# A change to a kernel

A Trainium2 kernel in raw Bass. Each change is traced through the code before it is run; then its result is given, and at the end why.

## The inputs

The reference program's inputs, by name, type and shape:

~~~text
x: float32 [16, 512, 1024]
ctx_2048: float32 [16, 512, 1024]
L0_xattn_ssm_kernel: float32 [64, 1024]
L0_xattn_D: float32 [64]
L0_ffn_router_w: float32 [1024, 32]
L0_ffn_router_bias: float32 [32]
L0_ffn_w_gate: float32 [32, 1024, 512]
L0_ffn_w_up: float32 [32, 1024, 512]
L0_ffn_w_down: float32 [32, 512, 1024]
L0_ffn_sw_gate: float32 [1024, 1024]
L0_ffn_sw_up: float32 [1024, 1024]
L0_ffn_sw_down: float32 [1024, 1024]
~~~

## The kernel

This version passes the check below. Parts that the changes do not touch are left out, as marked.

~~~python
import concourse.bass as bass
from concourse import mybir
from contextlib import ExitStack
F32 = mybir.dt.float32
F32R = mybir.dt.float32r
I32 = mybir.dt.int32
ALU = mybir.AluOpType
ACT = mybir.ActivationFunctionType
AXX = mybir.AxisListType.X
P = 128
B, CH, L = 16, 512, 1024
HD = 8
HEADS = CH // HD
PAIRS = HD * (HD + 1) // 2
LB = L // P
LAGS = HD // 2
XC = HD + LAGS - 1
# ... lines 18 to 24 stand in the diff
EPS = 1e-5
E, EG, GSZ, TKG, K = 32, 8, 4, 4, 8
I, SI = 512, 1024
SCALE = 2.5
RB = 8
LIST = NTOK
LROWS = LIST // P
EXPERT_TILES = NTOK * K // P + E
SH0 = EXPERT_TILES
SH1 = SH0 + NTILE
TILES = SH1 + NTILE
TCOLS = -(-TILES // P)
NE = E + SI // I
GU, DN = 4, 2
UNITS = GU + DN
C_ID, C_TRI, C_ONE = 0, 128, 256
# ... lines 41 to 46 left out
F_EXPERT, F_FIRST, F_ROW = range(3)
# ... lines 48 to 65 left out
        self.sem, self.n = sem, 0
# ... lines 67 to 73 left out
class Step:
    def __init__(self, block, u):
        self.block, self.u = block, u
    def n(self, k):
        return 8 * self.block + (self.u - k)
    def half(self, k):
        return 4 * self.block + (self.u - k) // 2
    def slot(self, k):
        return (self.u - k) % 2
    def on(self, k):
        return not isinstance(self.block, int) or 0 <= self.n(k) < 64
    def past(self, k):
        return self.n(k) if not isinstance(self.block, int) else min(max(self.n(k), 0), 64)
NORM, INS, KVS, CONV, TAIL, OUT, ROUTE = 0, 1, 1, 2, 3, 3, 4
LOOPED = (2, 8)
BLOCKS = 9
STEPS = 68
def walk(eng, step, chain=None):
    for block in range(LOOPED[0]):
        for u in range(8):
            step(Step(block, u))
    with eng.Fori(0, LOOPED[1] - LOOPED[0]) as turn:
        block = turn + LOOPED[0]
        if chain:
            chain.restart(eng)
        for u in range(8):
            step(Step(block, u))
    if chain:
        chain.restart(eng)
    for block in range(LOOPED[1], BLOCKS):
        for u in range(8):
            if 8 * block + u < STEPS:
                step(Step(block, u))
def wait(eng, sem, value):
    if not isinstance(value, int) or value > 0:
        eng.wait_ge(sem, value)
def settle(pool, turns):
    pool.sem_inc(turns, 1)
def list_tile(pool, lists, toki, place, t, listed):
    for k in range(K):
# ... lines 114 to 116 left out
def load_weights(sp, raw, w_ld, gate, up, down, before_unit):
# ... lines 118 to 123 left out
    for q in range(DN):
        before_unit(GU + q)
        sp.dma_start(raw[:, L // P + 2 * q:L // P + 2 * q + 2, :],
# ... lines 127 to 131 left out
def head_rows(t, head):
    v = t.rearrange("b (h c) l -> h c b l", c=HD)
    return v[bass.ds(head, 1)].rearrange("o c b l -> (o c) b l")
def mix_and_route(nc, A, keep):
# ... lines 136 to 138 left out
    with es:
        def sb(name, shape, dt=F32):
            return es.enter_context(nc.sbuf_tensor(name, shape, dt))
        def sem(name):
            return es.enter_context(nc.semaphore(name))
        kT = [sb(f"kT{i}", [P, LB, XC * B]) for i in range(2)]
        qT = [sb(f"qT{i}", [P, LB, XC * B]) for i in range(2)]
        kv = [sb(f"kv{i}", [P, 2, COLS]) for i in range(2)]
        khi = [sb(f"khi{i}", [P, LB, COLS], F32R) for i in range(2)]
# ... lines 148 to 156 stand in the diff
        rws = sb("rws", [P, LB, E])
        biasb = sb("biasb", [P, E])
        junk = sb("junk", [P, L])
        mv_in = sb("mv_in", [P, 2])
        sd_in = sb("sd_in", [P, 3])
        mv_out = sb("mv_out", [P, 2])
        sd_out = sb("sd_out", [P, 3])
        lg = sb("lg", [P, RB, E])
# ... lines 165 to 169 left out
        wn = sb("wn", [P, RB, E])
        key = sb("key", [P, RB, E])
        runs = sb("runs", [P, RB + 1, E])
# ... lines 173 to 191 stand in the diff
            return bass.AP(tensor=v.tensor, offset=v.offset, ap=[list(v.ap[0])] + dims)
        yps = [es.enter_context(nc.psum_tensor(f"yps{i}", [P, 2, 512], F32)) for i in range(2)]
        y4 = es.enter_context(nc.psum_tensor("y4", [P, LB, HALF], F32))
        ps = es.enter_context(nc.psum_tensor("ps", [P, 2 * 512], F32))
        pss = es.enter_context(nc.psum_tensor("pss", [P, 512], F32))
# ... lines 197 to 203 stand in the diff
        mean_out, var_out, sqrt_out = sem("mean_out"), sem("var_out"), sem("sqrt_out")
        scale_in, normed, scale_out, normed2 = (sem("scale_in"), sem("normed"), sem("scale_out"),
                                                sem("normed2"))
        kv_built, kv_high, kv_low = sem("kv_built"), sem("kv_high"), sem("kv_low")
        xin_mm, q_copied = sem("xin_mm"), sem("q_copied")
        y_mm, y4_mm, y_used, y4_used = sem("y_mm"), sem("y4_mm"), sem("y_used"), sem("y4_used")
        reduced = sem("reduced")
        out_mm, out_added = sem("out_mm"), sem("out_added")
        x2T_mm, x2T_copied = sem("x2T_mm"), sem("x2T_copied")
        lg_mm, lg_copied, scored = sem("lg_mm"), sem("lg_copied"), sem("scored")
        chose, rank_mm, rank_used = sem("chose"), sem("rank_mm"), sem("rank_used")
        placed, listed, place_free = sem("placed"), sem("listed"), sem("place_free")
        dve_seq, pool_turns = sem("dve_seq"), sem("pool_turns")
        block = es.enter_context(nc.Block())
        @block.sync
        def _(sp):
            sp.dma_start(kp[:, P - 1:P - 1 + L], kern).then_inc(setup_ld, 16)
            sp.dma_start(sd_in[0:HEADS, 0:1], dvec.rearrange("(h o) -> h o", o=1)).then_inc(setup_ld, 16)
# ... lines 222 to 226 left out
            sp.dma_start(lists[0:E * LIST, :].rearrange("(p n) o -> p (n o)", p=P), zero_i)\
# ... lines 228 to 231 left out
            sp.dma_start(kph, kp_hi.bitcast(F32)).then_inc(kpad_st, 16)
            sp.wait_ge(kp_low, 1)
            sp.dma_start(kpl, kp_lo.bitcast(F32)).then_inc(kpad_st, 16)
# ... lines 235 to 240 stand in the diff
                        sp.wait_ge(kpad_st, 32)
                    wait(sp, y_mm, GROUPS * (n - 1))
                    sp.dma_start(thi[i][:, :].bitcast(F32), kernel_blocks(kph, n)).then_inc(t_ld[i], 16)
                    sp.dma_start(tlo[i][:, :].bitcast(F32), kernel_blocks(kpl, n)).then_inc(t_ld[i], 16)
                if s.on(NORM):
                    n, i = s.n(NORM), s.slot(NORM)
                    wait(sp, kv_built, GROUPS * (n - 1))
                    sp.dma_start(kT[i][:, :, :], ctx[bass.ds(n, 1)].rearrange("o p m c -> (o p) m c"))\
                        .then_inc(k_ld[i], 16)
# ... lines 250 to 258 stand in the diff
                    sp.dma_start(xnd[bass.ds(s.n(OUT) * P, P), :], xn2[s.slot(OUT)][:, :])\
                        .then_inc(xn_st[s.slot(OUT)], 16)
            walk(sp, step)
            sp.wait_ge(x2_st, 16 * NTILE)
            for i in range(2):
                sp.wait_ge(xn_st[i], 16 * NTILE // 2)
        @block.gpsimd
        def _(pool):
            def pair_products(s, q):
# ... lines 268 to 270 left out
                if q == 0:
                    pool.wait_ge(k_ld[s.slot(KVS)], 16 * (s.half(KVS) + 1))
                wait(pool, kv_low, GROUPS * n + q - 1)
                row = XC * B
                pool.tensor_tensor(kv[q % 2][:, :, 0:MAIN].rearrange("p r (d c) -> p r d c", d=LAGS),
                                   view(kk, 2 * q, 0, [[row, 2], [0, LAGS], [1, P]]),
                                   view(kk, 2 * q, 0, [[row, 2], [B, LAGS], [1, P]]), ALU.mult)
                pool.tensor_tensor(kv[q % 2][:, :, MAIN:COLS],
                                   kk[:, 2 * q:2 * q + 2, 0:HALF], kk[:, 2 * q:2 * q + 2, HALF:2 * HALF],
                                   ALU.mult).then_inc(kv_built, 1)
            def kv_lower(s, q):
# ... lines 282 to 284 left out
                pool.wait_ge(kv_high, GROUPS * n + q + 1)
                pool.tensor_tensor(klo[i][:, 2 * q:2 * q + 2, :], kv[q % 2][:, :, :],
                                   khi[i][:, 2 * q:2 * q + 2, :].bitcast(F32), ALU.subtract).then_inc(kv_low, 1)
            def step(s):
                pair_products(s, 0)
                pair_products(s, 1)
                kv_lower(s, 0)
                pair_products(s, 2)
                kv_lower(s, 1)
# ... lines 294 to 303 stand in the diff
                for t in tiles:
                    list_tile(pool, lists, toki, place, t, listed)
                if RB - 1 in tiles:
                    pool.wait_ge(listed, 16 * RB * K * (r + 1))
                    pool.sem_inc(place_free, 1)
            pool.sem_inc(place_free, 1)
# ... lines 310 to 316 stand in the diff
                if not s.on(KVS):
                    return
                n, i = s.n(KVS), s.slot(KVS)
                act.wait_ge(kv_built, GROUPS * n + q + 1)
                wait(act, y_mm, GROUPS * (n - 1))
                act.activation(khi[i][:, 2 * q:2 * q + 2, :], kv[q % 2][:, :, :], ACT.Copy).then_inc(kv_high, 1)
            def copy_queries(s):
                n, q = s.n(INS), qT[s.slot(INS)]
                act.wait_ge(xin_mm, n + 1)
                wait(act, y_used, GROUPS * (n - 1))
                v = ps[:, :].rearrange("p (m t) -> p m t", m=LB)
                act.activation(q[:, :, 0:P], v, ACT.Copy)
                act.activation(q[:, :, P:XC * B], v[:, :, 0:XC * B - P], ACT.Copy).then_inc(q_copied, 1)
            def statistics(src, mv, sd, n, mean, var, root):
                act.activation(junk[:, :], src[:, :], ACT.Copy, scale=-1.0 / L, accum_out=mv[:, 0:1]).then_inc(mean, 1)
                act.wait_ge(mean, n + 1)
                act.activation(junk[:, :], src[:, :], ACT.Square, bias=mv[:, 0:1], accum_out=mv[:, 1:2])\
                    .then_inc(var, 1)
                act.wait_ge(var, n + 1)
                act.activation(sd[:, 0:1], mv[:, 1:2], ACT.Sqrt, scale=1.0 / L,
                               bias=con[:, C_EPS:C_EPS + 1]).then_inc(root, 1)
            def step(s):
                kv_higher(s, 0)
                if s.on(INS):
                    copy_queries(s)
# ... lines 342 to 354 stand in the diff
                    n = s.n(OUT)
                    act.wait_ge(out_added, n + 1)
# ... lines 357 to 375 stand in the diff
            act.wait_ge(kp_ready, 1)
            act.activation(kp_hi, kp, ACT.Copy).then_inc(kp_high, 1)
            act.wait_ge(setup_ld, 80)
            act.wait_ge(kpad_st, 32)
            walk(act, step)
        @block.vector
        def _(dve):
# ... lines 383 to 385 left out
            def scale_and_shift(sd, mv):
                link(dve.reciprocal(sd[:, 1:2], sd[:, 0:1]))
                return dve.tensor_tensor(sd[:, 2:3], mv[:, 0:1], sd[:, 1:2], ALU.mult)
# ... lines 389 to 457 stand in the diff
                two = sb_[:, :, :].rearrange("p t (g a c) -> p (t g) a c", a=2, c=2)
                dve.tensor_tensor(pm[:, :, 0:2], two[:, :, :, 0], two[:, :, :, 1], ALU.max)
                link(dve.tensor_tensor(pm[:, :, 2:4], two[:, :, :, 0], two[:, :, :, 1], ALU.min))
                g = gs[:, :, :].rearrange("p t g -> p (t g)")
                gb = gsel[:, :, :].rearrange("p t g -> p (t g)")
                dve.tensor_tensor(g, pm[:, :, 0], pm[:, :, 1], ALU.max)
                dve.tensor_tensor(gb, pm[:, :, 0], pm[:, :, 1], ALU.min)
                link(dve.tensor_tensor(pm[:, :, 2], pm[:, :, 2], pm[:, :, 3], ALU.max))
                link(dve.tensor_tensor(gb, gb, pm[:, :, 2], ALU.max))
                link(dve.tensor_tensor(g, g, gb, ALU.add))
                other = gs[:, :, :].rearrange("p t (o g) -> p t o g", o=1).to_broadcast([P, RB, EG, EG])
                own = gs[:, :, :].rearrange("p t (g o) -> p t g o", o=1).to_broadcast([P, RB, EG, EG])
                dve.tensor_tensor(cmp8[:, 0], other, own, ALU.is_gt)
                link(dve.tensor_tensor(cmp8[:, 1], other, own, ALU.is_equal))
                before = con[:, C_GT:C_GT + EG * EG].rearrange("p (o g h) -> p o g h", o=1, g=EG)\
                    .to_broadcast([P, RB, EG, EG])
                link(dve.tensor_tensor(cmp8[:, 1], cmp8[:, 1], before, ALU.mult))
                link(dve.tensor_tensor(cmp8[:, 0], cmp8[:, 0], cmp8[:, 1], ALU.add))
                link(dve.tensor_reduce(gsel[:, :, :], cmp8[:, 0], AXX, ALU.add))
                link(dve.tensor_scalar(gsel[:, :, :], gsel[:, :, :], float(TKG), None, ALU.is_lt))
                link(dve.tensor_tensor(msk[:, :, :].rearrange("p t (g c) -> p (t g) c", c=GSZ),
                                       sb_[:, :, :].rearrange("p t (g c) -> p (t g) c", c=GSZ),
# ... lines 480 to 485 stand in the diff
                for t in range(RB):
                    last = dve.match_replace(rep[:, t, :], top[:, t, :], msk[:, t, :], -3e38)
                link(last)
                dve.tensor_tensor(chosen[:, :, :], rep[:, :, :], msk[:, :, :], ALU.not_equal)\
                    .then_inc(chose, 1)
                dve.wait_ge(chose, r + 1)
                link(dve.tensor_tensor(wn[:, :, :], sc[:, :, :], chosen[:, :, :], ALU.mult))
                link(dve.tensor_reduce(ws[:, :], wn[:, :, :], AXX, ALU.add))
                link(dve.reciprocal(ws[:, :], ws[:, :]))
                link(dve.tensor_tensor(wn[:, :, :], wn[:, :, :],
                                       ws[:, :].rearrange("p (t o) -> p t o", o=1).to_broadcast([P, RB, E]),
                                       ALU.mult))
                link(dve.tensor_scalar(wn[:, :, :], wn[:, :, :], SCALE, None, ALU.mult))
            def count(r):
                dve.wait_ge(rank_mm, r + 1)
                total = pss[:, RB * E:2 * RB * E].rearrange("p (t e) -> p t e", e=E)
                link(dve.tensor_copy(runs[:, 0, :], cnt[:, :]))
                for t in range(RB):
                    link(dve.tensor_tensor(runs[:, t + 1, :], runs[:, t, :], total[:, t, :], ALU.add))
                dve.tensor_copy(cnt[:, :], runs[:, RB, :])
                link(dve.tensor_tensor(key[:, :, :], runs[:, 0:RB, :],
                                       pss[:, 0:RB * E].rearrange("p (t e) -> p t e", e=E), ALU.add))
                dve.tensor_tensor(key[:, :, :], key[:, :, :],
                                  con[:, C_EB:C_EB + E].rearrange("p (o e) -> p o e", o=1)
                                  .to_broadcast([P, RB, E]), ALU.add).then_inc(rank_used, 1)
                dve.wait_ge(rank_used, r + 2)
            def assign(r):
                link(dve.scalar_tensor_tensor(out=key[:, :, :], in0=key[:, :, :], scalar=1.0,
                                              in1=chosen[:, :, :], op0=ALU.add, op1=ALU.mult))
                for t in range(RB):
                    last = dve.max(top[:, t, :], key[:, t, :])
                link(last)
                link(dve.tensor_tensor(wide, key[:, :, :].rearrange("p t (o e) -> p t o e", o=1)
                                       .to_broadcast([P, RB, K, E]),
                                       top[:, :, :].rearrange("p t (k o) -> p t k o", o=1)
                                       .to_broadcast([P, RB, K, E]), ALU.is_equal))
                link(dve.tensor_tensor(wide, wide, wn[:, :, :].rearrange("p t (o e) -> p t o e", o=1)
                                       .to_broadcast([P, RB, K, E]), ALU.mult))
                dve.tensor_reduce(wpick[:, bass.ds(r * RB, RB), :], wide, AXX, ALU.add)
                link(dve.tensor_scalar(vslot[:, bass.ds(r * RB, RB), :], top[:, :, :], -1.0, None, ALU.add))
                dve.wait_ge(place_free, r + 1)
                link(dve.tensor_scalar(place[:, :, :], top[:, :, :], -1.0, None, ALU.add))
                link(dve.tensor_copy(toki[:, :], tokf[:, :]))
                dve.tensor_scalar(tokf[:, :], tokf[:, :], float(RB * P), None, ALU.add)\
                    .then_inc(placed, 1)
# ... lines 531 to 536 stand in the diff
            link(dve.tensor_copy(tokf[:, :], con[:, C_TOK:C_TOK + RB]))
            dve.tensor_tensor(kp[:, P - 1:P], kp[:, P - 1:P], sd_in[0:HEADS, 0:1], ALU.add)\
                .then_inc(kp_ready, 1)
            dve.wait_ge(kp_high, 1)
            dve.tensor_tensor(kp_lo, kp, kp_hi.bitcast(F32), ALU.subtract).then_inc(kp_low, 1)
# ... lines 542 to 556 stand in the diff
                n, sl = s.n(CONV), s.slot(CONV)
                if g == 0:
                    pe.wait_ge(t_ld[sl], 32 * (s.half(CONV) + 1))
                pe.wait_ge(kv_low, GROUPS * n + g + 1)
                wait(pe, y_used, GROUPS * n + g - 1)
                passes = ((thi, khi), (thi, klo), (tlo, khi))
                for lb in (2 * g, 2 * g + 1):
                    for d in range(lb + 1):
                        c = slice(d * P, (d + 1) * P)
                        for i, (tt, kk) in enumerate(passes):
                            last = pe.matmul(yps[g % 2][:, lb % 2, :], tt[sl][:, c], kk[sl][:, lb - d, 0:MAIN],
                                             start=(d == 0 and i == 0), stop=(d == lb and i == 2))
                last.then_inc(y_mm, 1)
            def conv_opposite(s):
                if not s.on(CONV):
# ... lines 572 to 578 stand in the diff
                    for i, (tt, kk) in enumerate(passes):
                        last = pe.matmul(y4[:, d:LB, :], tt[sl][:, c], kk[sl][:, 0:LB - d, MAIN:COLS],
                                         start=(d == 0 and i == 0), stop=(d == LB - 1 and i == 2))
                last.then_inc(y4_mm, 1)
            def step(s):
# ... lines 584 to 619 stand in the diff
                wait(pe, lg_copied, s.past(ROUTE) + int(s.on(ROUTE)))
                m = chosen[:, :, :].rearrange("p t e -> p (t e)")
                pe.matmul(pss[:, 0:RB * E], con[:, C_TRI:C_TRI + P], m, start=True, stop=True)
                pe.matmul(pss[:, RB * E:2 * RB * E], con[:, C_ONE:C_ONE + P], m, start=True, stop=True)\
# ... lines 624 to 626 left out
            ranks(Step(BLOCKS, 0), NTILE // RB - 1)
def routes(s, u, since=2):
    return s.u == u and (not isinstance(s.block, int) or since <= s.block)
def plan(nc, A, keep):
    es = ExitStack()
    with es:
        def sb(name, shape, dt=F32):
            return es.enter_context(nc.sbuf_tensor(name, shape, dt))
        con, vslot, cnt, table = (keep[k] for k in ("con", "vslot", "cnt", "table"))
        orow = keep["orow"]
        fields = sb("fields", [P, TCOLS * P, OFIELDS], I32)
        over = sb("over", [P, EXPERT_TILES])
        rows = sb("rows", [P, EXPERT_TILES])
        nti = sb("nti", [P, E], I32)
# ... lines 641 to 643 left out
        spot = sb("spot", [P, NTILE * K])
        part = sb("part", [P, NTILE * K])
        past = sb("past", [P, TCOLS, NE - 1])
        pastn = sb("pastn", [P, TCOLS, NE - 1])
        ex = sb("ex", [P, TCOLS])
        at = sb("at", [P, TCOLS])
# ... lines 650 to 652 left out
        tab = sb("tab", [P, TCOLS, FIELDS], I32)
        otab = sb("otab", [P, TCOLS, OFIELDS], I32)
# ... lines 655 to 659 left out
        block = es.enter_context(nc.Block())
        @block.gpsimd
        def _(pool):
            for t in range(RB):
                list_tile(pool, A["lists"], keep["toki"], keep["place"], t, last_listed)
            pool.wait_ge(last_listed, 16 * RB * K)
        @block.sync
# ... lines 667 to 679 left out
        @block.vector
        def _(dve):
# ... lines 682 to 684 left out
            link(dve.tensor_scalar(nti[:, :], cnt[:, :], float(P - 1), None, ALU.add))
            link(dve.tensor_scalar(nti[:, :], nti[:, :], P.bit_length() - 1, None, ALU.logical_shift_right))
            link(dve.tensor_scalar(nt[:, 0:E], nti[:, :], 1.0, None, ALU.max))
            link(dve.tensor_tensor_scan(tend[:, 0:E], con[:, C_ONE:C_ONE + E], nt[:, 0:E], 0.0,
                                        ALU.mult, ALU.add))
# ... lines 690 to 716 left out
            dve.tensor_tensor(tab[:, :, F_ROW], rowf[:, :], at[:, :], ALU.add).then_inc(tab_ready, 1)
# ... lines 718 to 729 left out
class Tile:
# ... lines 731 to 735 left out
    def n(self, k=0):
        return self.first + self.u + k + 2 * self.turn
    def slot(self, k=0):
        return (self.first + self.u + k) % 2
    def half(self, k=0):
        return (self.first + self.u + k) // 2 + self.turn
    def on(self, k=0):
        return not self.fixed or 0 <= self.n(k) < TILES
# ... lines 744 to 766 left out
def feed_forward(nc, A, keep):
# ... lines 768 to 770 left out
    with es:
        def sb(name, shape, dt=F32):
            return es.enter_context(nc.sbuf_tensor(name, shape, dt))
        def sem(name):
            return es.enter_context(nc.semaphore(name))
# ... lines 776 to 778 left out
        ident = con[:, C_ID:C_ID + P]
        KX, KH = L // P, I // P
# ... lines 781 to 792 left out
        gps = es.enter_context(nc.psum_tensor("gps", [P, 512], F32))
        ups = es.enter_context(nc.psum_tensor("ups", [P, 512], F32))
        xps = es.enter_context(nc.psum_tensor("xps", [P, 1024], F32))
        hps = es.enter_context(nc.psum_tensor("hps", [P, 512], F32))
        yps = es.enter_context(nc.psum_tensor("yps", [P, 1024], F32))
        hi_gu, lo_gu, hi_dn, lo_dn = sem("hi_gu"), sem("lo_gu"), sem("hi_dn"), sem("lo_dn")
        idx_ld = [sem(f"idx_ld{i}") for i in range(2)]
        x_ld = [sem(f"xg_ld{i}") for i in range(2)]
# ... lines 801 to 803 left out
        pick_ld = [sem(f"pick_ld{k}") for k in range(K // 2)]
# ... lines 805 to 810 left out
        block = es.enter_context(nc.Block())
# ... lines 812 to 816 left out
        def _(sp):
# ... lines 818 to 839 left out
            for i in range(2):
                sp.wait_ge(half_st[i], 16 * NTILE // 2)
# ... lines 842 to 847 left out
        def _(pool):
            def load_list(t, slot, turns):
                row = entry(pool, t, F_ROW, (E + 1) * LROWS - 1)
                wait(pool, x_ld[slot], 16 * turns)
                pool.dma_start(idx[slot][:, :], lists[bass.ds(row * P, P), :]).then_inc(idx_ld[slot], 16)
            def gather(t, slot, turns):
                wait(pool, xT_mm, t - 1 if not isinstance(t, int) else max(t - 1, 0))
                pool.wait_ge(idx_ld[slot], 16 * (turns + 1))
                settle(pool, pool_turns)
                pool.indirect_dma_start(out=xg[slot][:, :], out_offset=None, in_=xnd,
                                        in_offset=bass.IndirectOffsetOnAxis(ap=idx[slot][:, 0:1], axis=0))\
                    .then_inc(x_ld[slot], 16)
            def fetch_picks(m, slot, half):
                if not isinstance(m, int) or m > 0:
                    pool.wait_ge(pick_used, K // 2 * (m - 1) + 1)
# ... lines 863 to 866 left out
                for k in range(K // 2):
                    if not isinstance(m, int) or m > 0:
                        pool.wait_ge(pick_used, K // 2 * (m - 1) + k + 1)
# ... lines 870 to 882 left out
            def store(c, i):
                wait(pool, y_st[i], 16 * c.half(-1))
# ... lines 885 to 889 left out
                pool.indirect_dma_start(out=yd, in_=yrow[i][:, :], in_offset=None,
                                        out_offset=bass.IndirectOffsetOnAxis(ap=yidx[i][:, 0:1], axis=0),
                                        bounds_check=NTOK * K - 1, oob_is_err=False).then_inc(y_st[i], 16)
# ... lines 893 to 902 left out
        def _(act):
# ... lines 904 to 908 left out
            def split_dn(e):
                for q in range(DN):
                    act.wait_ge(w_ld[GU + q], 16 * (e + 1))
                    act.activation(whi[:, KX + 2 * q:KX + 2 * q + 2, :], raw[:, KX + 2 * q:KX + 2 * q + 2, :],
                                   ACT.Copy).then_inc(hi_dn, 1)
            def x_high(t):
                act.wait_ge(xT_mm, t + 1)
                act.activation(xhi[:, :, :].rearrange("p k t -> p (k t)"), xps[:, :], ACT.Copy).then_inc(x_hi, 1)
            def tile(c):
                t = c.n()
                store_sum(c)
                if c.on():
                    act.wait_ge(gu_mm, t + 1)
                    wait(act, hT_mm, t)
# ... lines 923 to 928 left out
                if c.on(-1) and c.part(-1) is None:
                    act.wait_ge(down_mm, t)
                    wait(act, y_st[c.slot(-1)], 16 * c.half(-1))
                    act.activation(yrow[c.slot(-1)][:, 0:512], yps[:, 0:512], ACT.Copy).then_inc(y_act, 1)
                if c.on():
                    act.wait_ge(hT_mm, t + 1)
                    act.activation(hhi[:, :, :].rearrange("p k t -> p (k t)"), hps[:, :], ACT.Copy).then_inc(h_hi, 1)
# ... lines 936 to 942 left out
            def store_sum(c):
                half = c.part(-2)
# ... lines 945 to 951 left out
                act.dma_start(head_rows(out, n), yrow[i][:, :]).then_inc(out_st[i], 16)
# ... lines 953 to 956 left out
            for i in range(2):
                act.wait_ge(out_st[i], 16 * NTILE // 2)
        @block.vector
        def _(dve):
# ... lines 961 to 976 left out
            def add_picks(m, i, turns, half):
                dve.wait_ge(acc_ld[i], 16 * (turns + 1))
                for k in range(K // 2):
                    dve.wait_ge(pick_ld[k], 16 * (m + 1))
                    at = K // 2 * half + k
                    dve.scalar_tensor_tensor(
                        out=yrow[i][:, :], in0=picked[k][:, :],
                        scalar=wpick[:, bass.ds(m - half * NTILE, 1), at:at + 1].rearrange("p o k -> p (o k)"),
                        in1=yrow[i][:, :], op0=ALU.mult, op1=ALU.add).then_inc(pick_used, 1)
                    dve.wait_ge(pick_used, K // 2 * m + k + 1)
            def tile(c):
                t = c.n()
                if c.on():
                    dve.wait_ge(silu_done, t + 1)
                    dve.tensor_tensor(hb[:, :], hb[:, :], ups[:, :], ALU.mult).then_inc(h_done, 1)
# ... lines 992 to 997 left out
                if c.part(-1) is not None:
                    add_picks(c.n(-1 - SH0), i, c.half(-1 - SH0), c.part(-1))
                    dve.wait_ge(down_mm, t)
                    dve.tensor_tensor(yrow[i][:, :], yrow[i][:, :], yps[:, :], ALU.add).then_inc(y_dve, 1)
                elif c.on(-1):
                    dve.wait_ge(down_mm, t)
                    wait(dve, y_st[i], 16 * c.half(-1))
                    dve.tensor_copy(yrow[i][:, 512:1024], yps[:, 512:1024]).then_inc(y_dve, 1)
# ... lines 1006 to 1018 left out
        def _(pe):
# ... lines 1020 to 1026 left out
            def transpose_rows(t, slot, turns):
                pe.wait_ge(x_ld[slot], 16 * (turns + 1))
                for m in range(KX):
                    last = pe.transpose(xps[:, m * P:(m + 1) * P], xg[slot][:, m * P:(m + 1) * P], ident)
                last.then_inc(xT_mm, 1)
            def tile(c):
                t = c.n()
                if c.on():
                    e = expert(pe, t)
                    pe.wait_ge(x_lo, t + 1)
                    wait(pe, h_done, t)
                    for m in range(KX):
                        if m % 2 == 0:
                            pe.wait_ge(lo_gu, GU * e + m // 2 + 1)
                        last = three(xhi[:, m, :], xlo[:, m, :], m, (gps[:, :], ups[:, :]),
                                     m == 0, m == KX - 1)
                    last.then_inc(gu_mm, 1)
                if c.on(1):
                    transpose_rows(c.n(1), c.slot(1), c.half(1))
                if c.on(-1):
                    e = expert(pe, c.n(-1))
                    pe.wait_ge(h_lo, t)
                    if c.part(-2) is None:
                        wait(pe, y_act, c.n(-1))
                    wait(pe, y_dve, c.n(-1))
                    for m in range(KH):
                        if m % 2 == 0:
                            pe.wait_ge(lo_dn, DN * e + m // 2 + 1)
                        last = three(hhi[:, m, :], hlo[:, m, :], KX + m,
                                     (yps[:, 0:512], yps[:, 512:1024]), m == 0, m == KH - 1)
                    last.then_inc(down_mm, 1)
                if c.on():
                    pe.wait_ge(h_done, t + 1)
                    for m in range(KH):
                        last = pe.transpose(hps[:, m * P:(m + 1) * P], hb[:, m * P:(m + 1) * P], ident)
                    last.then_inc(hT_mm, 1)
            transpose_rows(0, 0, 0)
            walk_tiles(pe, tile)
def program(nc, x, ctx, kern, dvec, rw, bias, w_gate, w_up, w_down, sw_gate, sw_up, sw_down,
# ... lines 1066 to 1077 left out
    with ExitStack() as es:
        def sb(name, shape, dt=F32):
            return es.enter_context(nc.sbuf_tensor(name, shape, dt))
# ... lines 1081 to 1112 left out
~~~

## The check

Each version is built for the chip and then run in the instruction-level simulator with its race detector on. The run must end, and the outputs must be finite and agree with the reference within bounds. A version can fail by a data race, a semaphore race, a deadlock, NaN or inf, wrong values, a read of memory that it has not written, or a refusal by the build. The simulator fills memory that was never written with NaN and refuses most reads of bytes that still belong to an earlier tile.

## Change 1, to the kernel above

~~~diff
--- before.py
+++ after.py
@@ -18,7 +18,9 @@
 MAIN = LAGS * HD * B
 HALF = HD // 2 * B
 COLS = PAIRS * B
-SLOTS = HD * HD * B
+PLANE = 2 * HD * B
+ROWS = HD // 2 + 1
+SLOTS = ROWS * PLANE
 GROUPS = LB // 2
 NTOK = B * CH
 NTILE = NTOK // P
@@ -148,9 +150,9 @@
         klo = [sb(f"klo{i}", [P, LB, COLS], F32R) for i in range(2)]
         thi = [sb(f"thi{i}", [P, L], F32R) for i in range(2)]
         tlo = [sb(f"tlo{i}", [P, L], F32R) for i in range(2)]
-        prod = sb("prod", [P, LB // 2, HD * HD * B])
+        prod = [sb(f"prod{i}", [P, 2, SLOTS]) for i in range(2)]
         osb = [sb(f"osb{i}", [P, LB, P]) for i in range(2)]
-        xin = sb("xin", [P, L])
+        xin = [sb(f"xin{i}", [P, L]) for i in range(2)]
         xres = sb("xres", [P, L])
         xn2 = [sb(f"xn2{i}", [P, L]) for i in range(2)]
         x2T = sb("x2T", [P, LB, P])
@@ -173,19 +175,19 @@
         pm = sb("pm", [P, RB * EG, 4])
         gs = sb("gs", [P, RB, EG])
         gsel = sb("gsel", [P, RB, EG])
+        wide4 = sb("wide", [P, RB, K, E])
         top = sb("top", [P, RB, K])
         ws = sb("ws", [P, RB])
         tokf = sb("tokf", [P, RB])
         con, vslot, wpick, cnt = keep["con"], keep["vslot"], keep["wpick"], keep["cnt"]
         toki, place = keep["toki"], keep["place"]
         ident = con[:, C_ID:C_ID + P]
-        kp = prod[0:HEADS, 0:2, :].rearrange("p a b -> p (a b)")[:, 0:P + L]
+        kp = kv[0][0:HEADS, :, :].rearrange("p a b -> p (a b)")
         kp_hi = khi[0][0:HEADS, 0:2, :].rearrange("p a b -> p (a b)")
         kp_lo = klo[0][0:HEADS, 0:2, :].rearrange("p a b -> p (a b)")
-        zero_i = prod[:, 2:4, :].rearrange("p a b -> p (a b)").bitcast(I32)
-        wide = prod[:, 0:2, :].rearrange("p a (k e) -> p (a k e)", e=E)\
-            .rearrange("p (t k e) -> p t k e", t=RB, k=K)
-        cmp8 = prod[:, 0:1, :].rearrange("p a b -> p (a b)")\
+        wide = wide4[:, :, :, :]
+        zero_i = wide4[:, :, :, :].rearrange("p t k e -> p (t k e)").bitcast(I32)
+        cmp8 = wide4[:, 0:RB // 2].rearrange("p t k e -> p (t k e)")\
             .rearrange("p (s t g h) -> p s t g h", s=2, t=RB, g=EG)
         def view(t, block, at, dims):
             v = t[:, block, at:at + 1]
@@ -197,7 +199,7 @@
         setup_ld, kp_zero, kp_ready = sem("setup_ld"), sem("kp_zero"), sem("kp_ready")
         kp_high, kp_low = sem("kp_high"), sem("kp_low")
         kpad_st, lists_st = sem("kpad_st"), sem("lists_st")
-        x_ld, r_ld = sem("x_ld"), sem("r_ld")
+        x_ld, r_ld = [sem(f"x_ld{i}") for i in range(2)], sem("r_ld")
         k_ld, t_ld = [sem(f"k_ld{i}") for i in range(2)], [sem(f"t_ld{i}") for i in range(2)]
         x2_st, xn_st = sem("x2_st"), [sem(f"xn_st{i}") for i in range(2)]
         mean_in, var_in, sqrt_in = sem("mean_in"), sem("var_in"), sem("sqrt_in")
@@ -235,6 +237,10 @@
             def kernel_blocks(padded, n):
                 return bass.AP(tensor=padded.tensor, offset=n * (L + P), ap=[[1, P], [1, L]])
             def step(s):
+                if s.on(NORM):
+                    n, i = s.n(NORM), s.slot(NORM)
+                    wait(sp, xin_mm, n - 1)
+                    sp.dma_start(xin[i][:, :], head_rows(x, n)).then_inc(x_ld[i], 16)
                 if s.on(KVS):
                     n, i = s.n(KVS), s.slot(KVS)
                     if isinstance(n, int) and n == 0:
@@ -250,9 +256,6 @@
                 if s.on(OUT):
                     wait(sp, x2_st, 16 * s.n(OUT))
                     sp.dma_start(xres[:, :], head_rows(x, s.n(OUT))).then_inc(r_ld, 16)
-                if s.on(NORM):
-                    wait(sp, xin_mm, s.n(NORM))
-                    sp.dma_start(xin[:, :], head_rows(x, s.n(NORM))).then_inc(x_ld, 16)
                 if s.on(OUT):
                     sp.wait_ge(normed2, s.n(OUT) + 1)
                     sp.dma_start(x2d[bass.ds(s.n(OUT) * P, P), :], xres[:, :]).then_inc(x2_st, 16)
@@ -294,10 +297,8 @@
                 pair_products(s, 3)
                 kv_lower(s, 2)
                 kv_lower(s, 3)
-                if s.u >= 6 and routes(s, s.u, 1):
-                    list_tokens(s.block - 1, (s.u - 6,))
-                if s.u < 5 and routes(s, s.u, 2):
-                    list_tokens(s.block - 2, ((2,), (3,), (4,), (5,), (6, 7))[s.u])
+                if s.u < 7 and routes(s, s.u, 2):
+                    list_tokens(s.block - 2, ((0,), (1,), (2,), (3,), (4,), (5,), (6, 7))[s.u])
             def list_tokens(r, tiles):
                 pool.wait_ge(placed, r + 1)
                 settle(pool, pool_turns)
@@ -310,7 +311,7 @@
             pool.wait_ge(lists_st, 32)
             pool.wait_ge(kpad_st, 32)
             walk(pool, step)
-            list_tokens(NTILE // RB - 2, (6, 7))
+            list_tokens(NTILE // RB - 2, (4, 5, 6, 7))
         @block.scalar
         def _(act):
             def kv_higher(s, q):
@@ -342,13 +343,17 @@
                 kv_higher(s, 1)
                 if s.on(NORM):
                     n = s.n(NORM)
-                    act.wait_ge(x_ld, 16 * (n + 1))
+                    act.wait_ge(x_ld[s.slot(NORM)], 16 * (s.half(NORM) + 1))
                     wait(act, scale_in, n)
-                    statistics(xin, mv_in, sd_in, n, mean_in, var_in, sqrt_in)
+                    statistics(xin[s.slot(NORM)], mv_in, sd_in, n, mean_in, var_in, sqrt_in)
                 kv_higher(s, 2)
+                if s.on(ROUTE):
+                    act.wait_ge(x2T_mm, s.n(ROUTE) + 1)
+                    act.activation(x2T[:, :, :].rearrange("p k t -> p (k t)"), ps[:, :], ACT.Copy)\
+                        .then_inc(x2T_copied, 1)
                 if s.on(NORM):
                     act.wait_ge(scale_in, s.n(NORM) + 1)
-                    act.activation(xin[:, :], xin[:, :], ACT.Identity,
+                    act.activation(xin[s.slot(NORM)][:, :], xin[s.slot(NORM)][:, :], ACT.Identity,
                                    bias=sd_in[:, 2:3], scale=sd_in[:, 1:2]).then_inc(normed, 1)
                 kv_higher(s, 3)
                 if s.on(OUT):
@@ -357,19 +362,15 @@
                     wait(act, scale_out, n)
                     statistics(xres, mv_out, sd_out, n, mean_out, var_out, sqrt_out)
                 if s.on(ROUTE):
-                    act.wait_ge(x2T_mm, s.n(ROUTE) + 1)
-                    act.activation(x2T[:, :, :].rearrange("p k t -> p (k t)"), ps[:, :], ACT.Copy)\
-                        .then_inc(x2T_copied, 1)
+                    act.wait_ge(lg_mm, s.n(ROUTE) + 1)
+                    act.activation(lg[:, (s.u - ROUTE) % RB, :], pss[:, 0:E], ACT.Copy)\
+                        .then_inc(lg_copied, 1)
                 if s.on(OUT):
                     act.wait_ge(scale_out, s.n(OUT) + 1)
                     wait(act, xn_st[s.slot(OUT)], 16 * s.half(OUT))
                     wait(act, x2T_mm, s.n(OUT) - 1)
                     act.activation(xn2[s.slot(OUT)][:, :], xres[:, :], ACT.Identity,
                                    bias=sd_out[:, 2:3], scale=sd_out[:, 1:2]).then_inc(normed2, 1)
-                if s.on(ROUTE):
-                    act.wait_ge(lg_mm, s.n(ROUTE) + 1)
-                    act.activation(lg[:, (s.u - ROUTE) % RB, :], pss[:, 0:E], ACT.Copy)\
-                        .then_inc(lg_copied, 1)
                 if routes(s, 3, 1):
                     act.wait_ge(lg_copied, s.n(ROUTE) + 1)
                     act.activation(sc[:, :, :], lg[:, :, :], ACT.Sigmoid).then_inc(scored, 1)
@@ -389,69 +390,66 @@
             def times_queries(s, k, g):
                 if not s.on(k):
                     return
-                n, q, y = s.n(k), qT[s.slot(k)], yps[g % 2]
-                row, at = XC * B, 2 * (g % 2)
+                n, q, y, to = s.n(k), qT[s.slot(k)], yps[g % 2], prod[g % 2]
+                row = XC * B
                 dve.wait_ge(y_mm, GROUPS * n + g + 1)
                 dve.wait_ge(q_copied, n + 1)
-                dve.tensor_tensor(view(prod, at, 0, [[SLOTS, 2], [(HD + 1) * B, LAGS], [1, P]]),
+                dve.tensor_tensor(view(to, 0, 0, [[SLOTS, 2], [2 * (HD + 1) * B, LAGS], [2, P]]),
                                   y[:, :, :].rearrange("p r (d c) -> p r d c", d=LAGS),
                                   view(q, 2 * g, 0, [[row, 2], [0, LAGS], [1, P]]), ALU.mult)
-                dve.tensor_tensor(view(prod, at, 5 * P, [[SLOTS, 2], [P, LAGS - 1], [1, P]]),
+                dve.tensor_tensor(view(to, 0, 1, [[SLOTS, 2], [PLANE, LAGS - 1], [2, P]]),
                                   y[:, :, P:MAIN].rearrange("p r (d c) -> p r d c", d=LAGS - 1),
                                   view(q, 2 * g, B, [[row, 2], [B, LAGS - 1], [1, P]]), ALU.mult)\
                     .then_inc(y_used, 1)
-                dve.wait_ge(y_used, GROUPS * n + g + 1)
-            def opposite_pairs(s, k, h):
+            def opposite_and_sum(s, k, g):
                 if not s.on(k):
                     return
-                n, q = s.n(k), qT[s.slot(k)]
-                y, row, blocks = y4[:, 4 * h:4 * h + 4, :], XC * B, LB // 2
+                n, q, to = s.n(k), qT[s.slot(k)], prod[g % 2]
+                y, row = y4[:, 2 * g:2 * g + 2, :], XC * B
                 dve.wait_ge(y4_mm, n + 1)
-                dve.tensor_tensor(view(prod, 0, (4 * (HD + 1)) * B, [[SLOTS, blocks], [1, HALF]]),
-                                  y, view(q, 4 * h, 0, [[row, blocks], [1, HALF]]), ALU.mult)
-                dve.tensor_tensor(view(prod, 0, HD * B, [[SLOTS, blocks], [(HD + 1) * B, HD // 2], [1, B]]),
+                dve.tensor_tensor(view(to, 0, 2 * 4 * (HD + 1) * B, [[SLOTS, 2], [2, HALF]]),
+                                  y, view(q, 2 * g, 0, [[row, 2], [1, HALF]]), ALU.mult)
+                dve.tensor_tensor(view(to, 0, 2 * HD * B, [[SLOTS, 2], [2 * (HD + 1) * B, HD // 2], [2, B]]),
                                   y.rearrange("p m (c b) -> p m c b", b=B),
-                                  view(q, 4 * h, HALF, [[row, blocks], [B, HD // 2], [1, B]]), ALU.mult)\
+                                  view(q, 2 * g, HALF, [[row, 2], [B, HD // 2], [1, B]]), ALU.mult)\
                     .then_inc(y4_used, 1)
-                dve.wait_ge(y4_used, 2 * n + h + 1)
-            def reduce(s, k, h):
-                if not s.on(k):
-                    return
-                n = s.n(k)
+                dve.wait_ge(y4_used, GROUPS * n + g + 1)
                 wait(dve, out_mm, n - 1)
-                dve.tensor_reduce(osb[s.slot(k)][:, 4 * h:4 * h + 4, :],
-                                  prod[:, :, :].rearrange("p m (t c) -> p m c t", t=HD), AXX, ALU.add)\
-                    .then_inc(reduced, 1)
-                dve.wait_ge(reduced, 2 * n + h + 1)
+                dve.tensor_reduce(osb[s.slot(k)][:, 2 * g:2 * g + 2, :],
+                                  view(to, 0, 0, [[SLOTS, 2], [2, P], [PLANE, ROWS], [1, 2]]),
+                                  mybir.AxisListType.XY, ALU.add).then_inc(reduced, 1)
+                dve.wait_ge(reduced, GROUPS * n + g + 1)
             def step(s):
                 times_queries(s, TAIL, 3)
-                reduce(s, TAIL, 1)
-                if routes(s, 4, 1):
-                    choose(s.block - 1)
-                if routes(s, 5, 1):
+                opposite_and_sum(s, TAIL, 2)
+                times_queries(s, CONV, 0)
+                opposite_and_sum(s, TAIL, 3)
+                if routes(s, 6, 1):
                     count(s.block - 1)
-                times_queries(s, CONV, 0)
                 times_queries(s, CONV, 1)
                 if s.on(NORM):
                     dve.wait_ge(sqrt_in, s.n(NORM) + 1)
                     wait(dve, normed, s.n(NORM))
                     scale_and_shift(sd_in, mv_in).then_inc(scale_in, 1)
-                opposite_pairs(s, CONV, 0)
-                reduce(s, CONV, 0)
+                opposite_and_sum(s, CONV, 0)
+                if routes(s, 4, 1):
+                    choose_groups(s.block - 1)
+                if routes(s, 5, 1):
+                    choose(s.block - 1)
+                if routes(s, 7, 1):
+                    assign(s.block - 1)
+                times_queries(s, CONV, 2)
                 if s.on(OUT):
                     n, xr = s.n(OUT), xres
                     dve.wait_ge(r_ld, 16 * (n + 1))
                     dve.wait_ge(out_mm, n + 1)
                     dve.tensor_tensor(xr[:, :], xr[:, :], ps[:, :], ALU.add).then_inc(out_added, 1)
-                if routes(s, 5, 1):
-                    assign(s.block - 1)
-                times_queries(s, CONV, 2)
+                opposite_and_sum(s, CONV, 1)
                 if s.on(OUT):
                     dve.wait_ge(sqrt_out, n + 1)
                     wait(dve, normed2, n)
                     scale_and_shift(sd_out, mv_out).then_inc(scale_out, 1)
-                opposite_pairs(s, CONV, 1)
-            def choose(r):
+            def choose_groups(r):
                 dve.wait_ge(scored, r + 1)
                 link(dve.tensor_tensor(sb_[:, :, :], sc[:, :, :],
                                        biasb[:, :].rearrange("p (o e) -> p o e", o=1).to_broadcast([P, RB, E]), ALU.add))
@@ -480,6 +478,7 @@
                                        gsel[:, :, :].rearrange("p t (g o) -> p (t g) o", o=1)
                                        .to_broadcast([P, RB * EG, GSZ]), ALU.mult))
                 link(dve.tensor_scalar(msk[:, :, :], msk[:, :, :], 0.0, None, ALU.add))
+            def choose(r):
                 for t in range(RB):
                     last = dve.max(top[:, t, :], msk[:, t, :])
                 link(last)
@@ -531,6 +530,9 @@
             dve.sem_inc(rank_used, 1)
             dve.memset(kp[:, 0:P - 1], 0.0).then_inc(kp_zero, 1)
             dve.memset(zero_i, 0).then_inc(kp_zero, 1)
+            for to in prod:
+                v = view(to, 0, 3 * PLANE + 1, [[SLOTS, 2], [2, 2 * P]])
+                dve.memset(v, 0.0)
             dve.memset(kp[:, P - 1 + L:P + L], 0.0)
             dve.memset(cnt[:, :], 0.0)
             dve.wait_ge(setup_ld, 80)
@@ -542,15 +544,12 @@
             dve.wait_ge(kp_low, 1)
             dve.wait_ge(lists_st, 32)
             walk(dve, step, seq)
+            choose_groups(NTILE // RB - 1)
             choose(NTILE // RB - 1)
             count(NTILE // RB - 1)
             assign(NTILE // RB - 1)
         @block.tensor
         def _(pe):
-            def free(s, ins_now=0, out_now=0):
-                wait(pe, q_copied, s.past(INS) + ins_now)
-                wait(pe, out_added, s.past(OUT) + out_now)
-                wait(pe, x2T_copied, s.past(ROUTE))
             def conv(s, g):
                 if not s.on(CONV):
                     return
@@ -572,7 +571,7 @@
                     return
                 n, sl = s.n(CONV), s.slot(CONV)
                 pe.wait_ge(kv_low, GROUPS * (n + 1))
-                wait(pe, y4_used, 2 * n)
+                wait(pe, y4_used, GROUPS * n)
                 passes = ((thi, khi), (thi, klo), (tlo, khi))
                 for d in range(LB):
                     c = slice(d * P, (d + 1) * P)
@@ -584,36 +583,41 @@
                 conv(s, 0)
                 if s.on(INS):
                     pe.wait_ge(normed, s.n(INS) + 1)
-                    free(s)
+                    wait(pe, q_copied, s.past(INS))
+                    wait(pe, x2T_copied, s.past(ROUTE))
+                    wait(pe, out_added, s.past(OUT))
                     for m in range(LB):
-                        last = pe.transpose(ps[:, m * P:(m + 1) * P], xin[:, m * P:(m + 1) * P], ident)
+                        last = pe.transpose(ps[:, m * P:(m + 1) * P],
+                                            xin[s.slot(INS)][:, m * P:(m + 1) * P], ident)
                     last.then_inc(xin_mm, 1)
                 conv(s, 1)
                 conv_opposite(s)
-                if s.on(OUT):
-                    pe.wait_ge(reduced, 2 * (s.n(OUT) + 1))
-                    free(s, ins_now=int(s.on(INS)))
-                    for m in range(LB):
-                        last = pe.transpose(ps[:, m * P:(m + 1) * P], osb[s.slot(OUT)][:, m, :], ident)
-                    last.then_inc(out_mm, 1)
-                conv(s, 2)
                 if s.on(ROUTE):
                     pe.wait_ge(normed2, s.n(ROUTE) + 1)
-                    free(s, ins_now=int(s.on(INS)), out_now=int(s.on(OUT)))
+                    wait(pe, q_copied, s.past(INS) + int(s.on(INS)))
+                    wait(pe, out_added, s.past(OUT))
                     for m in range(LB):
                         last = pe.transpose(ps[:, m * P:(m + 1) * P],
                                             xn2[s.slot(ROUTE)][:, m * P:(m + 1) * P], ident)
                     last.then_inc(x2T_mm, 1)
-                conv(s, 3)
+                conv(s, 2)
+                if s.on(OUT):
+                    pe.wait_ge(reduced, GROUPS * (s.n(OUT) + 1))
+                    wait(pe, q_copied, s.past(INS) + int(s.on(INS)))
+                    wait(pe, x2T_copied, s.past(ROUTE) + int(s.on(ROUTE)))
+                    for m in range(LB):
+                        last = pe.transpose(ps[:, m * P:(m + 1) * P], osb[s.slot(OUT)][:, m, :], ident)
+                    last.then_inc(out_mm, 1)
                 if s.on(ROUTE):
                     pe.wait_ge(x2T_copied, s.n(ROUTE) + 1)
                     wait(pe, lg_copied, s.past(ROUTE))
-                    pe.wait_ge(rank_used, s.block + int(s.u > 4))
+                    pe.wait_ge(rank_used, s.block + int(s.u > 5))
                     for m in range(LB):
                         last = pe.matmul(pss[:, 0:E], x2T[:, m, :], rws[:, m, :],
                                          start=(m == 0), stop=(m == LB - 1))
                     last.then_inc(lg_mm, 1)
-                if routes(s, 4, 1):
+                conv(s, 3)
+                if routes(s, 5, 1):
                     ranks(s, s.block - 1)
             def ranks(s, r):
                 pe.wait_ge(chose, r + 1)
~~~

### Trace

1. Diff, in order.
 - PLANE=256, ROWS=5, SLOTS=1280.
 - `prod` becomes two [P,2,1280] buffers; `xin` becomes two.
 - New `wide4`. `kp` moves to `kv[0]`; `zero_i`, `wide` and `cmp8` move to `wide4`.
 - `x_ld` becomes two semaphores; the SP load of x moves to the head of the step.
 - Pool listing goes to u=0..6, with a tail of (4,5,6,7).
 - ACT: the x2T copy moves earlier, the lg copy goes before `normed2`, and `xin` is slotted.
 - DVE: new product layout; `opposite_pairs` and `reduce` merge per group into `opposite_and_sum`; `choose` is split; the order of the step changes.
 - DVE setup: memset of odd slots.
 - PE: `free` becomes explicit waits; ROUTE goes before OUT; `y4_used` is counted in GROUPS; `ranks` is at u=5.

2. Space. `prod` is 2*2*1280*4 = 20480 B against 16384 before. `wide` adds 8192 and `xin` 4096, so growth is 16384 B per partition. Tensors with printed shapes come to roughly 200 KB, and `keep` adds several more. The full total cannot be formed, since some allocations are left out. No overflow is shown.

3. Aliases.
 - `kp` needs P+L = 1152 columns; `kv[0]` gives 2*576 = 1152.
 - Does Pool overwrite `kp` too early? `pool.wait_ge(kpad_st, 32)` precedes its walk. The kpl store behind that count follows `sp.wait_ge(kp_low, 1)`, hence the last read of `kp`.
 - `zero_i` has 2048 elements, as before. DVE passes `dve.wait_ge(lists_st, 32)` before its walk reuses `wide4`.

4. Are all product slots written before the reduction?
 - Even slots, halved to 0..639: lag d writes d*144..d*144+127, that is 0-127, 144-271, 288-415, 432-559.
 - The opposite writes give 576-639 and 128-143, 272-287, 416-431, 560-575. The cover is complete.
 - Odd slots: planes 0..2 come from the second product. Planes 3 and 4 come from the memset, first element 769, last 769+510 = 1279.
 - Channels match too. Lag d, source c lands at channel c+d, carrying into the next plane; y4 at 576 lands on channels 4..7, and the other four on channels 0..3.

5. The reduction reads [2,P,ROWS,2], four free dimensions, and sums the last two. The Trainium skill, on SBUF, describes an operand by a start address and a 4-D layout of step/count pairs, so four fit. Output is [P,2,128], which is the `osb` slice.

6. Reuse of `prod`. DVE order in a step: tq(TAIL,3) in prod1, sum(TAIL,2) in prod0, tq(CONV,0) in prod0, sum(TAIL,3) in prod1, tq(CONV,1) in prod1, sum(CONV,0) in prod0, tq(CONV,2) in prod0, sum(CONV,1) in prod1. Each refill follows `dve.wait_ge(reduced, GROUPS * n + g + 1)`. The removed wait on `y_used` is followed by the wait on `y4_used`, posted by a later instruction of the same strict-FIFO queue, before the reduction reads.

7. PSUM. `y4` is one bank, 8*64*4 = 2048 B. PE waits `wait(pe, y4_used, GROUPS * n)`, so all four groups of the earlier tile are consumed. For `ps`, INS waits on all three past consumers; ROUTE waits on this step's `q_copied` and past `out_added`; OUT adds this step's `x2T_copied`. These keep each reader ahead of the next writer.

8. Does anything now read `qT` later than its overwriter assumes? The opposite products read `qT[s.slot(k)]`. Previously both halves ran at k=CONV, ahead of the next step's tq(TAIL,3). Now groups 2 and 3 run at k=TAIL, after `times_queries(s, TAIL, 3)`.
 - The writer is unchanged: `copy_queries` has `act.wait_ge(xin_mm, n + 1)` and `wait(act, y_used, GROUPS * (n - 1))`, then writes `qT[s.slot(INS)]`.
 - Take block 0, u=3. INS gives n=2, slot 0; TAIL gives n=0, slot (3-3)%2 = 0. It is the same buffer.
 - ACT waits for `y_used` >= 4. The fourth increment is tq(TAIL,3) for tile 0, the first DVE work of the step.
 - DVE then issues opposite_and_sum(TAIL,2), reading blocks 4 and 5 of qT[0], and later opposite_and_sum(TAIL,3), reading blocks 6 and 7. ACT may write all eight blocks meanwhile.

9. Could another edge order them?
 - `xin_mm` >= 3 comes from PE's INS transposes. Before them PE has conv(s,0), which waits for `kv_low`, `t_ld` and `y_used` >= 3. INS then waits for `normed`, `q_copied` >= 2, `x2T_copied` at zero and `out_added` >= past(OUT) = 0. None needs `y4_used` or `reduced` for tile 0's groups 2 and 3.
 - `conv_opposite`, which does wait for `y4_used`, is issued after the INS transposes.
 - ACT's earlier `kv_higher(s, 0)` waits on `kv_built` and `y_mm` only.
 - Later, at u=4, n=3 uses slot 1, tile 1 is at TAIL, and `y_used` >= 8 has the same hole. In steady state `out_added` covers tile n-3, not n-2. The hole recurs until the last queries.

10. Remaining places.
 - `xin[i]` is reloaded for tile n after `xin_mm` n-1, which covers tile n-2.
 - `rank_used`: count runs at u=6, and PE requires block+1 from u=6. Ranks at u=5 precedes it, so no cycle there.
 - `place_free`: listing r ends at u=6 and the next assign is at u=7. Block 8 lists tiles 0..3 and the tail lists 4..7.
 - conv(s,2) needs tq(CONV,0), which needs only conv(s,0); sum(CONV,0) needs `conv_opposite`, issued before conv 2. No deadlock appears.

11. Weighing. The new layout and the PE reordering hold. The unchanged `y_used` wait in `copy_queries` no longer covers the last two opposite reads of `qT`. ACT's write and DVE's reads of the same SBUF bytes have no order from the third query tile on. Wrong values would be only a possible consequence, while the race detector should see the missing edge. The forecast is a data race on `qT`.

Verdict before the run: it fails with a data race (chance of passing: 4 in 100).

### Result

The version failed with a data race.

~~~text
RaceCondition: Single-core race (core 0)
WRITE(qT0) without proper synchronization with prior op READ(qT0) which is DVE instruction #30, but this WRITE is only synchronized with DVE instructions through #29.
Prior Instruction I-2795 : DVE TensorTensor wait:S[y4_mm]>=1 out=[dt.float32@prod0_set+1152:[[2560, 128], [1280, 2], [2, 64]]] in=[dt.float32@y4_set+256:[[512, 128], [1, 128]], dt.float32@qT0_set+704:[[1408, 128], [176, 2], [1, 64]]] op=AluOpType.mult 
Current Instruction I-1693 : ACT Activation wait:S[y_used]>=4 out=[dt.float32@qT0_set:[[1408, 128], [176, 8], [1, 128]]] in=[dt.float32@ps_set:[[1024, 128], [1, 1024]], 0, 1, 0] func=ActivationFunctionType.Copy 
~~~

## Trying a fix

Step 8 found it: in `copy_queries`, ACT I-1693 passes `y_used` >= 4 and writes all of qT0, while DVE #30, I-2795, reads qT0 from +704, blocks 4 and 5. A repair needs a count posted after group 3's opposite products; `y4_used` supplies it.

~~~diff
--- before.py
+++ after.py
@@ -325,5 +325,5 @@
                 n, q = s.n(INS), qT[s.slot(INS)]
                 act.wait_ge(xin_mm, n + 1)
-                wait(act, y_used, GROUPS * (n - 1))
+                wait(act, y4_used, GROUPS * (n - 1))
                 v = ps[:, :].rearrange("p (m t) -> p m t", m=LB)
                 act.activation(q[:, :, 0:P], v, ACT.Copy)
~~~

`y4_used` at 4(n - 1) is posted by `opposite_and_sum(s, TAIL, 3)` of tile n - 2, behind every read of that `qT` slot in DVE's queue. The new risk is a cycle: that call follows `times_queries(s, CONV, 0)`, which needs only `conv(s, 0)` and the previous step's `q_copied`, and neither waits for this copy. No space or count changes. A fault hidden behind the first race remains possible, but the other reordered buffers appear covered. Chance of passing: 90 in 100.

The patched version passed the check.

The run confirms that ordering the refill behind `y4_used` removes the race; it was not run on a chip. This cures the fault. It ends the overlap of the query copy with the last opposite products, which was the race itself; the rest of the change stays. One phrase is false: of ACT I-1693, "writes all of qT0" should be 128 of 176 columns in each of eight blocks; the next activation writes the rest.

## Why change 1 failed

The rule, from the code: every DVE read of a `qT` buffer must be ordered before ACT refills it. Before the change, `opposite_pairs(s, CONV, 1)` stood ahead of the next step's `times_queries(s, TAIL, 3)` on the in-order DVE queue, so `y_used` covered it.

A chip is exposed too (not run): the Trainium skill's architecture overview calls unsynchronized access by parallel engines a real hazard, and a late read would take tile 2's queries.

The trace in hindsight. Step 8 decided it, and step 9 rightly finds no other edge; the result settles that doubt.

One false phrase, in step 10: tq(CONV,0) "needs only conv(s,0)". It also has `dve.wait_ge(q_copied, n + 1)` and stands behind earlier DVE work. The failing run stopped before it could test the conclusion of no deadlock; the patched version ran to the end.

The 16384 B growth, the product cover, the last memset element 1279 and the `rank_used` counts recount correctly. Step 2 left the space total open, with some allocations left out. The passing run shows that the space and the four-dimension reduction are accepted.

To carry over. When reads of a buffer that is refilled move later, find the semaphore that its refiller waits on and check that the count is still posted by the last read or by work ordered behind it, not by a reader that now comes earlier.
